# Attention and gated-FFN kernel: filler work redistributed between pairs, gate bursts moved earlier, layer-norm and weight-merge steps held behind the pending normalisation

A Trainium2 kernel in raw Bass for eight cores, reviewed for correctness before it was run.

## The reference

~~~python
import numpy as np
import jax
import jax.numpy as jnp
def _softmax(x, axis=-1):
    return jax.nn.softmax(x, axis=axis)
def _gelu(x):
    return jax.nn.gelu(x, approximate=True)
def _silu(x):
    return jax.nn.silu(x)
def _sigmoid(x):
    return jax.nn.sigmoid(x)
def _layernorm(x, axis=-1, eps=1e-5):
    m = jnp.mean(x, axis=axis, keepdims=True)
    v = jnp.var(x, axis=axis, keepdims=True)
    return (x - m) / jnp.sqrt(v + eps)
def _scatter_add(tgt, idx, src, axis=0):
    return tgt.at[idx].add(src)
def _segment_sum(src, seg, n):
    return jax.ops.segment_sum(src, seg, n)
kernel_name = 'mk_recurrent_d1_jaxref_1024_9c03bb'
def setup_inputs(seed: int = 0):
    np.random.seed(seed)
    _w = jnp.asarray
    def _L0_attn_setup():
        import jax, jax.numpy as jnp
        import numpy as np
        EMBED_DIM = 1024
        NUM_HEADS = 16
        HEAD_DIM = EMBED_DIM // NUM_HEADS
        BATCH = 2
        SEQ = 2048
        key = jax.random.key(seed)
        ks = jax.random.split(key, 9)
        f16 = jnp.float16
        def w(k):
            return (jax.random.normal(k, (EMBED_DIM, EMBED_DIM), dtype=jnp.float32) * 0.02).astype(f16)
        def b(k):
            return (jax.random.normal(k, (EMBED_DIM,), dtype=jnp.float32) * 0.02).astype(f16)
        hidden = (jax.random.normal(ks[0], (BATCH, SEQ, EMBED_DIM), dtype=jnp.float32) * 0.5).astype(f16)
        return {'hidden_states': hidden, 'wq': w(ks[1]), 'bq': b(ks[2]), 'wk': w(ks[3]), 'bk': b(ks[4]), 'wv': w(ks[5]), 'bv': b(ks[6]), 'wo': w(ks[7]), 'bo': b(ks[8])}
    _L0_attn_in = _L0_attn_setup()
    def _L0_ffn_setup():
        import jax, jax.numpy as jnp
        import numpy as np
        R = 64
        key = jax.random.key(seed)
        k1, k2, k3 = jax.random.split(key, 3)
        B, S, D_IN, D_OUT = (8, 4096, 1024, 1024)
        x = jax.random.normal(k1, (B, S, D_IN), dtype=jnp.float32)
        weight = jax.random.normal(k2, (D_OUT, D_IN), dtype=jnp.float32) * (1.0 / np.sqrt(D_IN))
        disha = jax.random.normal(k3, (R, D_OUT), dtype=jnp.float32) * 0.01
        return {'x': x, 'weight': weight, 'disha': disha}
    _L0_ffn_in = _L0_ffn_setup()
    _d = {
        "L0_attn_hidden_states": _L0_attn_in["hidden_states"],
        "L0_attn_wq": _L0_attn_in["wq"],
        "L0_attn_bq": _L0_attn_in["bq"],
        "L0_attn_wk": _L0_attn_in["wk"],
        "L0_attn_bk": _L0_attn_in["bk"],
        "L0_attn_wv": _L0_attn_in["wv"],
        "L0_attn_bv": _L0_attn_in["bv"],
        "L0_attn_wo": _L0_attn_in["wo"],
        "L0_attn_bo": _L0_attn_in["bo"],
        "L0_ffn_weight": _L0_ffn_in["weight"],
        "L0_ffn_disha": _L0_ffn_in["disha"],
    }
    _x0 = _d["L0_attn_hidden_states"]
    _d["L0_attn_hidden_states"] = jax.random.normal(jax.random.fold_in(jax.random.key(seed), 1), (8, 2048, 1024), dtype=_x0.dtype)
    del _x0
    return _d
def reference(L0_attn_hidden_states, L0_attn_wq, L0_attn_bq, L0_attn_wk, L0_attn_bk, L0_attn_wv, L0_attn_bv, L0_attn_wo, L0_attn_bo, L0_ffn_weight, L0_ffn_disha):
    def _L0_attn_ref(hidden_states, wq, bq, wk, bk, wv, bv, wo, bo):
        import jax, jax.numpy as jnp
        import numpy as np
        EMBED_DIM = 1024
        NUM_HEADS = 16
        HEAD_DIM = EMBED_DIM // NUM_HEADS
        BATCH = 2
        SEQ = 2048
        B, T, E = hidden_states.shape
        H, D = (NUM_HEADS, HEAD_DIM)
        scaling = jnp.asarray(D ** (-0.5), dtype=hidden_states.dtype)
        def shape_heads(x):
            return x.reshape(B, T, H, D).transpose(0, 2, 1, 3)
        q = shape_heads((hidden_states @ wq.T + bq) * scaling)
        k = shape_heads(hidden_states @ wk.T + bk)
        v = shape_heads(hidden_states @ wv.T + bv)
        scores = jnp.einsum('bhtd,bhsd->bhts', q, k)
        mask = jnp.triu(jnp.full((T, T), -10000.0, dtype=jnp.float32), k=1)
        attn = jax.nn.softmax(scores.astype(jnp.float32) + mask, axis=-1).astype(jnp.float16)
        out = jnp.einsum('bhts,bhsd->bhtd', attn, v)
        out = out.transpose(0, 2, 1, 3).reshape(B, T, E)
        return out @ wo.T + bo
    def _L0_ffn_ref(x, weight, disha):
        import jax, jax.numpy as jnp
        import numpy as np
        R = 64
        result = jnp.einsum('bsd,od->bso', x, weight)
        r = disha.shape[0]
        pooled = x.reshape(*x.shape[:-1], x.shape[-1] // r, r).sum(axis=-2)
        return result + pooled @ disha
    x = L0_attn_hidden_states
    xn = _layernorm(x, axis=-1)
    s = _L0_attn_ref(xn, L0_attn_wq, L0_attn_bq, L0_attn_wk, L0_attn_bk, L0_attn_wv, L0_attn_bv, L0_attn_wo, L0_attn_bo)
    g = _silu(_L0_ffn_ref(xn, L0_ffn_weight, L0_ffn_disha))
    x = x + s * g
    return x
~~~

## The kernel before

This version passed the check below.

~~~python
import numpy as np
import concourse.bass as bass
import concourse.mybir as mybir
from concourse.bass_utils import run_bass_kernel_spmd
from contextlib import ExitStack
F32 = mybir.dt.float32
F16 = mybir.dt.float16
AF = mybir.ActivationFunctionType
ALU = mybir.AluOpType
T, E, H, D = 2048, 1024, 16, 64
NP = 128
NTT = T // NP
ECH = E // NP
NTC = 4
NPAIR = H // 2
MM_US = 0.2155
EXP_SET = "natural_log_exp_and_others"
def batches():
    out, u = [], 0
    for tc in range(NTC):
        for p in range(NPAIR):
            for sc in range(0, 4 * tc + 4, 2):
                out.append((tc, p, [(u + i, sc + i, max(0, sc + i - 4 * tc) * NP) for i in range(2)]))
                u += 2
    return out
def fillers(tc):
    n = 4 * tc
    K = [[("K", t, p), ("Q", t, p)] for t in (tc, tc + 1) for p in range(NPAIR)]
    v0, v1 = ([("V", tt, h) for tt in range(n, n + 4)] for h in range(2))
    if tc == 3:
        o = [("O", tt, h) for tt in range(12) for h in range(2)]
        return [K[2] + K[3], K[4] + K[5], K[6] + K[7] + v1[:1], v1[1:3], v1[3:] + o[:3], o[3:10], o[10:17], o[17:]]
    q = [K[1] if tc == 0 else v0, K[2] + v1[:1], K[3] + v1[1:2], K[4] + v1[2:], K[5], K[6], K[7], K[8] + K[9]]
    if tc == 2:
        v3 = [("V", tt, 0) for tt in range(12, 16)]
        q = q[:5] + [q[5] + v3[:1], q[6] + v3[1:3], v3[3:] + q[7]]
    for i in range(4):
        q[i].append(("LN", n + 4 + i))
        q[i + 1].append(("T", n + 4 + i))
    for i in range(16):
        if i // 2 == 4 * tc + (i // 2) % 4:
            q[(4 if tc == 0 else 0) + i // 2 % 4].append(("WEFF", i))
    return q
GATES = {(1, 5): (0, 1), (1, 6): (2, 3), (1, 7): (4, 5), (2, 2): (6, 7), (2, 7): (8, 9), (3, 0): (10, 11),
         (3, 2): (12, 13), (3, 3): (14, 15)}
WEIGHT = {"T": 2, "LN": 0, "WEFF": 0}
def weight(w):
    return WEIGHT.get(w[0], ECH)
def schedule():
    order, due, tiles = [], [], []
    now = [0.0]
    burst = [False]
    bs = batches()
    def later(us, *token):
        due.append((now[0] + us, len(due), token))
    def advance(us):
        now[0] += us
        for d in sorted(x for x in due if x[0] <= now[0]):
            if not (burst[0] and d[2][0] in ("LNR", "LNA", "XL")):
                due.remove(d)
                order.append(d[2])
    def tile(kind, *which):
        n = len(tiles)
        tiles.append((kind,) + which)
        return n
    def evict(n):
        kind = tiles[n][0]
        order.append(("EV", n) + tiles[n])
        if kind == "Q" and tiles[n][1] * 8 + tiles[n][2] + 3 < 32:
            order.append(("WQK", tiles[n][1] * 8 + tiles[n][2] + 3))
        if kind == "V" and tiles[n][1:] == (NTT - 1, 1):
            order.append(("BO",))
        if kind == "O":
            tt, h = tiles[n][1:]
            wait = max([0.0] + [x[0] - now[0] for x in due if x[2][0] == "NRM"])
            later(wait, "OM", n, tt, h)
            later(wait + 2.2, "ST", tt, h)
            if h == 1 and tt + 2 < 12:
                later(wait + 2.2, "XR", tt + 2)
            if (tt, h) == (3, 1):
                order.append(("XF",))
    def whole(kind, *which):
        n = tile(kind, *which)
        if kind == "T":
            order.append(("T", n) + which)
            advance(0.6)
        else:
            order.append(("MM", n, 0, ECH))
            advance(ECH * MM_US)
        evict(n)
    def ln(tt):
        order.append(("LNS", tt))
        later(2.5, "LNR", tt)
        later(4.0, "LNA", tt)
        if tt + 2 < NTT:
            later(5.5, "XL", tt + 2)
    order += [("LNS", 0), ("LNR", 0), ("LNA", 0), ("LNS", 1), ("LNR", 1), ("LNS", 2), ("LNR", 2)]
    for tt in range(4):
        whole("T", tt)
        if tt < 3:
            order.append(("LNA", tt + 1))
        if tt == 0:
            order += [("LNS", 3), ("LNR", 3)]
        if tt > 0:
            whole("V", tt - 1, 0)
    whole("V", 3, 0)
    order += [("XL", 4), ("XL", 5), ("WL", 0), ("WL", 1)]
    whole("K", 0, 0)
    whole("Q", 0, 0)
    cur = [None, 0]
    def fill(q, count):
        done = 0
        while done < count and (q or cur[0] is not None):
            if cur[0] is None:
                w = q.pop(0)
                if w[0] == "LN":
                    ln(w[1])
                    continue
                if w[0] == "WEFF":
                    order.append(w)
                    if w[1] + 2 < 2 * ECH:
                        order.append(("WL", w[1] + 2))
                    continue
                if w[0] == "T":
                    for d in sorted(x for x in due if x[2][0] in ("LNR", "LNA") and x[2][1] == w[1]):
                        due.remove(d)
                        order.append(d[2])
                    whole(*w)
                    done += 2
                    continue
                cur[0], cur[1] = tile(*w), 0
            n, a = cur
            b = min(ECH, a + count - done)
            order.append(("MM", n, a, b))
            advance((b - a) * MM_US)
            done += b - a
            cur[1] = b
            if b == ECH:
                evict(n)
                cur[0] = None
        return done
    def gate(tts):
        done = fill([], ECH)
        order.append(("SILU",))
        burst[0] = True
        for tt in tts:
            for h in range(2):
                whole("G", tt, h)
        burst[0] = False
        order.append(("EXP",))
        if tts == (14, 15):
            order.append(("WO",))
        return done
    def needed(q, want):
        done = 0
        while any(w in q for w in want) or (cur[0] is not None and tiles[cur[0]] in want):
            done += fill(q, ECH - cur[1] if cur[0] is not None else ECH)
        return done
    lag = []
    def values(b):
        tc, p, units = bs[b]
        order.append(("PV", b))
        advance(sum(2 * (512 - off) for _, _, off in units) / 2400)
        if units[1][1] == 4 * tc + 3:
            k = tc * 8 + p
            order.append(("LNK", k))
            if k < 31:
                later(2.3, "NRM", k)
            return tc, p
        return None
    xb = [(tt, h) for tt in range(12, 16) for h in range(2)]
    q, over = [], 0
    for tc in range(NTC):
        if tc == 3:
            order += [("XR", 0), ("XR", 1)]
        slots = fillers(tc)
        for p in range(NPAIR):
            mine = [b for b, x in enumerate(bs) if x[:2] == (tc, p)]
            over += needed(q, [("K", tc, p), ("Q", tc, p)])
            q += slots[p]
            quota = sum(weight(w) for w in slots[p]) - over
            act = [sum(0.22 + 2 * (512 - off) * 0.83e-3 for _, _, off in bs[b][2]) for b in mine]
            own = [sum(3 * (512 - off) / 2400 for _, _, off in bs[b][2]) + 0.2 for b in mine]
            before = (tc, p - 1) if p else (tc - 1, 7)
            if before not in GATES and before[0] >= 0:
                act[1] += 2.0
            level = (sum(own) + max(quota, 0) * MM_US) / sum(act)
            share = [max(0.0, level * a - o) / MM_US for a, o in zip(act, own)]
            scale = max(quota, 0) / sum(share)
            due_by, emitted = 0.0, 0
            for i, b in enumerate(mine):
                units = bs[b][2]
                order.extend([("S", b), ("E", b, 0)])
                advance(sum(512 - off for _, _, off in units) / 2400 + 0.2)
                lag.append(b)
                end = None
                if len(lag) > 2:
                    c, r, old = bs[lag[0]]
                    for u, sc, _ in old:
                        emitted += needed(q, [("V", sc, r // 4)])
                    end = values(lag.pop(0))
                order.append(("E", b, 1))
                if tc == 3 and p >= 6 and units[0][1] in ((2, 6, 10, 14) if p == 6 else (0, 2, 6, 8)):
                    order.append(("XB",) + xb.pop(0))
                if end in GATES:
                    emitted += gate(GATES[end])
                due_by += share[i] * scale
                want = int(due_by + 0.5) - emitted
                if want > 0:
                    emitted += fill(q, want)
            over = emitted - quota
    fill(q, 10000)
    assert not q
    last = [tile("O", tt, h) for tt in range(12, 16) for h in range(2)]
    values(lag.pop(0))
    for n in last[:2]:
        order.append(("MM", n, 0, ECH - 1))
    values(lag.pop(0))
    for n in last[2:4]:
        order.append(("MM", n, 0, ECH - 1))
    order.append(("NRM", 31))
    advance(100.0)
    for n in last[:4]:
        order.append(("MM", n, ECH - 1, ECH))
    for i, n in enumerate(last):
        if i >= 4:
            order.append(("MM", n, 0, ECH))
        order.append(("EV", n) + tiles[n])
        order.append(("ST",) + tiles[n][1:])
    assert not due and not xb
    return order, tiles
def build_program():
    nc = bass.Bass("TRN2", target_bir_lowering=False)
    x_d = nc.dram_tensor("x", [T, E], F16, kind="ExternalInput").ap()
    wqk_d = nc.dram_tensor("wqk", [NPAIR, NP, 2 * ECH * NP], F16, kind="ExternalInput").ap()
    wv_d = nc.dram_tensor("wv", [2, NP, ECH, 512], F16, kind="ExternalInput").ap()
    wo_d = nc.dram_tensor("wo", [NP, ECH, E], F16, kind="ExternalInput").ap()
    wT_d = nc.dram_tensor("wT", [E, E], F32, kind="ExternalInput").ap()
    disha_d = nc.dram_tensor("disha", [64, E], F32, kind="ExternalInput").ap()
    bqk_d = nc.dram_tensor("bqk", [NP, 2 * ECH], F16, kind="ExternalInput").ap()
    bv_d = nc.dram_tensor("bv", [1, E], F16, kind="ExternalInput").ap()
    bo_d = nc.dram_tensor("bo", [1, E], F16, kind="ExternalInput").ap()
    tri_d = nc.dram_tensor("tri", [NP, NP], F16, kind="ExternalInput").ap()
    eye_d = nc.dram_tensor("eye", [NP, NP], F16, kind="ExternalInput").ap()
    out_d = nc.dram_tensor("out", [T, E], F32, kind="ExternalOutput").ap()
    base = (nc.sbuf_base + 31) // 32 * 32
    top = nc.sbuf_top
    used = 0
    def at(name, shape, dtype, off=None):
        nonlocal used
        per = int(np.prod(shape[1:])) * mybir.dt.size(dtype)
        if off is None:
            off = used
            used += (per + 31) // 32 * 32
        assert base + off + per <= top, (name, off, per, top - base)
        return nc.alloc_sbuf_tensor_at(name, shape, dtype, offset=base + off)
    KT = at("KT", [NP, ECH, T], F16)
    Vp = at("Vp", [NP, NTT, NPAIR, 192], F16)
    XG = at("XG", [NP, NTT + 1, ECH, NP], F16)
    o_QA = used
    QA = [at(f"QA{i}", [NP, ECH, 512], F16) for i in range(NTC - 1)]
    o_weff = used
    Weff = at("Weff", [NP, ECH, E], F16)
    o_wv = used
    wv = at("wv_sb", [NP, 2, ECH, 512], F16)
    wo = at("wo_sb", [NP, ECH, E], F16, o_weff)
    QA.append(at("QA3", [NP, ECH, 512], F16, o_wv))
    esb = [at(f"esb{i}", [NP, 512], F32, o_wv + 8192 + 2048 * i) for i in range(4)]
    o_wqk = used
    wqk = [at(f"wqk{i}", [NP, 2, ECH, NP], F16) for i in range(3)]
    o_PT = used
    PT = [at(f"PT{i}", [NP, 2, 512], F16) for i in range(6)]
    Rb = [at(f"Rb{i}", [NP, 512], F32) for i in range(2)]
    xin = [at(f"xin{i}", [NP, E], F16) for i in range(2)]
    xn = at("xn", [NP, E], F16)
    tri = at("tri_sb", [NP, NP], F16)
    eye = at("eye_sb", [NP, NP], F16)
    o_bvo = used
    bvb = at("bvb", [NP, E], F16)
    bob = at("bob", [NP, E], F16, o_bvo)
    st6 = [at(f"st6_{i}", [NP, 12], F32) for i in range(2)]
    mv = [at(f"mv_{i}", [NP, 2], F32) for i in range(2)]
    lnv = [at(f"lnv_{i}", [NP, 1], F32) for i in range(2)]
    rstd = [at(f"rstd_{i}", [NP, 1], F32) for i in range(2)]
    neg2 = at("neg2", [NP, 1], F32)
    epsc = at("epsc", [NP, 1], F32)
    bqk16 = at("bqk16", [NP, 2 * ECH], F16)
    bqk = at("bqk", [NP, 2 * ECH], F32)
    xfirst = [at(f"xfirst{i}", [NP, E], F16, o_PT + 2048 * i) for i in range(4)]
    wbuf = [at(f"wbuf{i}", [NP, 512], F32, o_QA + 2 * 8192 + 2048 * i) for i in range(2)]
    D2 = at("D2", [NP, E], F32, o_QA + 2 * 8192 + 4096)
    xlast = [at(f"xlast{i}", [NP, E], F16, o_QA + 2048 * i) for i in range(4)]
    elast = [at(f"elast{i}", [NP, 512], F32, o_wqk + 2048 * i if i < 6 else o_QA + 8192 + 2048 * (i - 6))
             for i in range(8)]
    tlast = [at(f"tlast{i}", [NP, 512], F32, o_PT + 2048 * i) for i in range(6)]
    ORDER, TILES = schedule()
    BS = batches()
    UNITS = [(u, tc, p, sc, off) for tc, p, units in BS for u, sc, off in units]
    masks = list(np.cumsum([1 if sc >= 4 * tc else 0 for _, tc, _, sc, _ in UNITS]))
    nth, seen = [], {}
    for t in TILES:
        nth.append(seen.get(t[0], 0))
        seen[t[0]] = nth[-1] + 1
    o_nth = {t[1:]: nth[n] for n, t in enumerate(TILES) if t[0] == "O"}
    BY_DVE = [27, 31]
    BY_POOL = [24, 25, 26, 28, 29, 30]
    tile_no = {t: n for n, t in enumerate(TILES)}
    def bank_of(n):
        k = n - (len(TILES) - 8)
        if k < 0 or k >= 6:
            return n % 2
        return (n % 2) if k < 2 else 2 + (k - 2)
    with ExitStack() as ctx:
        e = ctx.enter_context
        PSS = e(nc.psum_tensor("PSS", [NP, 4, 512], F32))
        PSO = e(nc.psum_tensor("PSO", [NP, 2, 512], F32))
        PSF = e(nc.psum_tensor("PSF", [NP, 2, 512], F32))
        sem = lambda n: e(nc.semaphore(n))
        s_eye, s_tri, s_bqk16, s_bv, s_bo, s_d2 = (sem(n) for n in ("s_eye", "s_tri", "s_bqk16", "s_bv", "s_bo", "s_d2"))
        s_wv = [sem(f"s_wv{i}") for i in range(2)]
        s_wo = sem("s_wo")
        s_wqk = [sem(f"s_wqk{i}") for i in range(3)]
        s_wt = [sem(f"s_wt{i}") for i in range(2)]
        s_xf = [sem(f"s_xf{i}") for i in range(4)]
        s_x = [sem(f"s_x{i}") for i in range(2)]
        s_ones, s_cst, s_cst0, s_weff = sem("s_ones"), sem("s_cst"), sem("s_cst0"), sem("s_weff")
        s_st, s_mv, s_ln, s_rstd, s_xn = (sem(n) for n in ("s_st", "s_mv", "s_ln", "s_rstd", "s_xn"))
        s_xl = sem("s_xl")
        s_tile = sem("s_tile")
        s_ev = {k: sem(f"s_ev{k}") for k in "TVKQGO"}
        s_s, s_exp, s_mask, s_pv = sem("s_s"), sem("s_exp"), sem("s_mask"), sem("s_pv")
        s_lnl, s_rb, s_nrm = sem("s_lnl"), sem("s_rb"), sem("s_nrm")
        s_mul, s_add, s_addp, s_bog, s_xb = (sem(n) for n in ("s_mul", "s_add", "s_addp", "s_bog", "s_xb"))
        s_out = [sem(f"s_out{i}") for i in range(4)]
        s_outlast = sem("s_outlast")
        block = e(nc.Block())
        def ps(n):
            b = bank_of(n)
            return PSF[:, b, :] if b < 2 else PSS[:, b - 2, :]
        psT = [PSF.ap().bitcast(F16)[:, i, :] for i in range(2)]
        tri2 = bass.AP(tri.ap().tensor, tri.ap().offset, [list(tri.ap().ap[0]), [0, 2], [1, NP]])
        def out_buffer(m):
            return esb[m % 4] if m < 24 else elast[m - 24]
        def keys(tc, ec):
            return XG[:, 4 * tc + 1:4 * tc + 5, ec, :]
        @block.sync
        def sync_program(sp):
            sp.dma_start(out=xfirst[0][:], in_=x_d[0:NP, :]).then_inc(s_xf[0], 16)
            sp.dma_start(out=eye[:], in_=eye_d).then_inc(s_eye, 16)
            for tt in range(1, 3):
                sp.dma_start(out=xfirst[tt][:], in_=x_d[tt * NP:(tt + 1) * NP, :]).then_inc(s_xf[tt], 16)
            sp.dma_start(out=wv[:, 0], in_=wv_d[0]).then_inc(s_wv[0], 16)
            sp.dma_start(out=xfirst[3][:], in_=x_d[3 * NP:4 * NP, :]).then_inc(s_xf[3], 16)
            sp.dma_start(out=bvb[:], in_=bv_d.to_broadcast([NP, E])).then_inc(s_bv, 16)
            sp.dma_start(out=bqk16[:], in_=bqk_d).then_inc(s_bqk16, 16)
            sp.dma_start(out=tri[:], in_=tri_d).then_inc(s_tri, 16)
            for c in range(3):
                sp.dma_start(out=wqk[c][:], in_=wqk_d[c].rearrange(
                    "p (a e o) -> p a e o", a=2, e=ECH)).then_inc(s_wqk[c], 16)
                if c == 1:
                    sp.dma_start(out=wv[:, 1], in_=wv_d[1]).then_inc(s_wv[1], 16)
            for t in ORDER:
                if t[0] == "WQK":
                    c = t[1]
                    sp.wait_ge(s_tile, tile_no["Q", (c - 3) // 8, (c - 3) % 8] + 1)
                    sp.dma_start(out=wqk[c % 3][:], in_=wqk_d[c % 8].rearrange(
                        "p (a e o) -> p a e o", a=2, e=ECH)).then_inc(s_wqk[c % 3], 16)
                elif t[0] == "XL" and t[1] >= 4:
                    tt = t[1]
                    if tt >= 6:
                        sp.wait_ge(s_xn, tt - 1)
                    sp.dma_start(out=xin[tt % 2][:], in_=x_d[tt * NP:(tt + 1) * NP, :]).then_inc(s_x[tt % 2], 16)
                elif t[0] == "WL":
                    i, ec, h = t[1], t[1] // 2, t[1] % 2
                    if i == 0:
                        sp.dma_start(out=D2[0:64, :], in_=disha_d).then_inc(s_d2, 16)
                        sp.dma_start(out=D2[64:128, :], in_=disha_d).then_inc(s_d2, 16)
                    if i >= 2:
                        sp.wait_ge(s_weff, i - 1)
                    sp.dma_start(out=wbuf[h][:], in_=wT_d[ec * NP:(ec + 1) * NP, h * 512:(h + 1) * 512]).then_inc(
                        s_wt[h], 16)
                elif t[0] == "BO":
                    sp.wait_ge(s_ev["V"], 2 * NTT)
                    sp.dma_start(out=bob[:], in_=bo_d.to_broadcast([NP, E])).then_inc(s_bo, 16)
                elif t[0] == "WO":
                    sp.wait_ge(s_tile, tile_no["G", NTT - 1, 1] + 1)
                    sp.dma_start(out=wo[:], in_=wo_d).then_inc(s_wo, 16)
                elif t[0] == "XR":
                    tt = t[1]
                    if tt < 2:
                        sp.wait_ge(s_xn, 15 + tt)
                    else:
                        sp.wait_ge(s_add, 2 * tt - 2)
                    sp.dma_start(out=xin[tt % 2][:], in_=x_d[tt * NP:(tt + 1) * NP, :]).then_inc(s_x[tt % 2], 16)
                elif t[0] == "XF":
                    sp.wait_ge(s_tile, tile_no["O", 3, 1] + 1)
                    for i in range(4):
                        sp.dma_start(out=xlast[i][:], in_=x_d[(12 + i) * NP:(13 + i) * NP, :]).then_inc(s_xl, 16)
                elif t[0] == "ST":
                    _, tt, h = t
                    m = o_nth[tt, h]
                    if m < 24:
                        sp.wait_ge(s_add, m + 1)
                    elif m in BY_DVE:
                        sp.wait_ge(s_add, 24 + BY_DVE.index(m) + 1)
                    else:
                        sp.wait_ge(s_addp, BY_POOL.index(m) + 1)
                    sp.dma_start(out=out_d[tt * NP:(tt + 1) * NP, h * 512:(h + 1) * 512],
                                 in_=out_buffer(m)[:]).then_inc(s_out[m % 4] if m < 24 else s_outlast, 16)
            for i in range(4):
                sp.wait_ge(s_out[i], 16 * len(range(i, 24, 4)))
            sp.wait_ge(s_outlast, 16 * 8)
        @block.tensor
        def tensor_program(pe):
            pe.wait_ge(s_eye, 16)
            def bank_free(n):
                if n >= 2 and bank_of(n) < 2:
                    before = n - 2 if n < len(TILES) - 2 else n - 6
                    pe.wait_ge(s_ev[TILES[before][0]], nth[before] + 1)
            for t in ORDER:
                if t[0] == "T":
                    _, n, tt = t
                    pe.wait_ge(s_xn, tt + 1)
                    bank_free(n)
                    for j in range(ECH):
                        ins = pe.transpose(psT[n % 2][:, j * NP:(j + 1) * NP], xn[:, j * NP:(j + 1) * NP], eye[:])
                    ins.then_inc(s_tile, 1)
                elif t[0] == "MM":
                    _, n, a, b = t
                    kind, i, j = TILES[n]
                    if a == 0:
                        bank_free(n)
                        if kind == "V":
                            pe.wait_ge(s_ev["T"], i + 1)
                            pe.wait_ge(s_wv[j], 16)
                        elif kind in "KQ":
                            pe.wait_ge(s_ev["T"], 4 * i + 4)
                            pe.wait_ge(s_wqk[(8 * i + j) % 3], 16 * ((8 * i + j) // 3 + 1))
                        elif kind == "G":
                            pe.wait_ge(s_weff, 2 * ECH)
                        else:
                            pe.wait_ge(s_nrm, 8 * (i // 4) + 8 - (b < ECH))
                            pe.wait_ge(s_wo, 16)
                            if bank_of(n) >= 2:
                                pe.wait_ge(s_exp, len(UNITS))
                    elif kind == "O" and i >= 12:
                        pe.wait_ge(s_nrm, 32)
                    for ec in range(a, b):
                        if kind == "V":
                            l, r = XG[:, i + 1, ec, :], wv[:, j, ec, :]
                        elif kind == "K":
                            l, r = wqk[(8 * i + j) % 3][:, 0, ec, :], keys(i, ec)
                        elif kind == "Q":
                            l, r = wqk[(8 * i + j) % 3][:, 1, ec, :], keys(i, ec)
                        elif kind == "G":
                            l, r = XG[:, i + 1, ec, :], Weff[:, ec, j * 512:(j + 1) * 512]
                        else:
                            l, r = QA[i // 4][:, ec, i % 4 * NP:(i % 4 + 1) * NP], wo[:, ec, j * 512:(j + 1) * 512]
                        ins = pe.matmul(ps(n), l, r, start=ec == 0, stop=ec == ECH - 1)
                    if b == ECH:
                        ins.then_inc(s_tile, 1)
                elif t[0] == "S":
                    tc, p, units = BS[t[1]]
                    if units[0][1] == 0:
                        pe.wait_ge(s_ev["K"], 8 * tc + p + 1)
                        pe.wait_ge(s_ev["Q"], 8 * tc + p + 1)
                    for i, (u, sc, off) in enumerate(units):
                        if u >= 2:
                            pe.wait_ge(s_exp, u - 1)
                        for h in range(2):
                            ins = pe.matmul(PSS[:, 2 * i + h, off:512],
                                            KT[64 * h:64 * h + 64, p, sc * NP:(sc + 1) * NP],
                                            QA[tc][64 * h:64 * h + 64, p, off:512], start=True, stop=True)
                        ins.then_inc(s_s, 1)
                elif t[0] == "PV":
                    tc, p, units = BS[t[1]]
                    for u, sc, off in units:
                        if sc >= 4 * tc:
                            pe.wait_ge(s_mask, int(masks[u]))
                        else:
                            pe.wait_ge(s_exp, u + 1)
                        if sc == 0 and u > 0:
                            pe.wait_ge(s_nrm, 8 * tc + p)
                        pe.wait_ge(s_ev["V"], nth[tile_no["V", sc, p // 4]] + 1)
                        if u == 0:
                            pe.wait_ge(s_ones, 1)
                        first, last = sc == 0, sc == 4 * tc + 3
                        pe.matmul(PSO[:, 0, off:512], Vp[:, sc, p, 0:128], PT[u % 6][:, 0, off:512],
                                  start=first, stop=last)
                        pe.matmul(PSO[:, 1, off:512], Vp[:, sc, p, 64:192], PT[u % 6][:, 1, off:512],
                                  start=first, stop=last).then_inc(s_pv, 1)
        @block.vector
        def vector_program(dve):
            for t in ORDER:
                if t[0] == "LNS":
                    tt = t[1]
                    if tt < 4:
                        x = xfirst[tt]
                        dve.wait_ge(s_xf[tt], 16)
                    else:
                        x = xin[tt % 2]
                        dve.wait_ge(s_x[tt % 2], 16 * (tt // 2 - 1))
                    if tt >= 2:
                        dve.wait_ge(s_mv, tt - 1)
                    dve.bn_stats(st6[tt % 2][:, 0:6], x[:, 0:512]).then_inc(s_st, 1)
                    dve.bn_stats(st6[tt % 2][:, 6:12], x[:, 512:1024]).then_inc(s_st, 1)
                    dve.wait_ge(s_st, 2 * tt + 2)
                    if tt >= 2:
                        dve.wait_ge(s_xn, tt - 1)
                    dve.bn_aggr(mv[tt % 2][:], st6[tt % 2][:]).then_inc(s_mv, 1)
                elif t[0] == "LNA":
                    tt = t[1]
                    dve.wait_ge(s_rstd, tt + 1)
                    if tt >= 1:
                        dve.wait_ge(s_tile, tile_no["T", tt - 1] + 1)
                    x = xfirst[tt] if tt < 4 else xin[tt % 2]
                    dve.tensor_scalar(xn[:], x[:], mv[tt % 2][:, 0:1], rstd[tt % 2][:],
                                      ALU.subtract, ALU.mult).then_inc(s_xn, 1)
                elif t[0] == "WEFF":
                    ec, h = t[1] // 2, t[1] % 2
                    c = slice(h * 512, (h + 1) * 512)
                    if t[1] == 0:
                        dve.wait_ge(s_d2, 32)
                    dve.wait_ge(s_wt[h], 16 * (ec + 1))
                    dve.tensor_add(Weff[:, ec, c], wbuf[h][:], D2[:, c]).then_inc(s_weff, 1)
                elif t[0] == "EV" and t[2] == "T" and t[3] >= 4:
                    _, n, _, tt = t
                    dve.wait_ge(s_tile, n + 1)
                    dve.tensor_copy(XG[:, tt + 1, :, :].rearrange("p a b -> p (a b)"), psT[n % 2]).then_inc(s_ev["T"], 1)
                elif t[0] == "EV" and t[2] == "V":
                    _, n, _, tt, h = t
                    if tt + h == 0:
                        dve.wait_ge(s_bv, 16)
                    dve.wait_ge(s_tile, n + 1)
                    v = Vp[:, tt, 4 * h:4 * h + 4, :]
                    v = bass.AP(v.tensor, v.offset, [list(v.ap[0]), [192, 4], [128, 2], [1, 64]])
                    dve.tensor_tensor(v, ps(n).rearrange("p (a b c) -> p a b c", a=4, b=2),
                                      bvb[:, h * 512:(h + 1) * 512].rearrange("p (a b c) -> p a b c", a=4, b=2),
                                      ALU.add).then_inc(s_ev["V"], 1)
                elif t[0] == "EV" and t[2] in "KQ":
                    _, n, kind, tc, p = t
                    if kind == "K" and tc + p == 0:
                        dve.wait_ge(s_bqk16, 16)
                        dve.tensor_copy(bqk[:], bqk16[:]).then_inc(s_cst, 1)
                        dve.wait_ge(s_cst, 1)
                    dve.wait_ge(s_tile, n + 1)
                    if kind == "K":
                        dve.tensor_scalar(KT[:, p, tc * 512:(tc + 1) * 512], ps(n), bqk[:, p:p + 1], None,
                                          ALU.add).then_inc(s_ev["K"], 1)
                    else:
                        if tc == 2 and p == 0:
                            dve.wait_ge(s_weff, 2 * ECH)
                        dve.tensor_scalar(QA[tc][:, p, :], ps(n), bqk[:, 8 + p:9 + p], None,
                                          ALU.add).then_inc(s_ev["Q"], 1)
                elif t[0] == "EV" and t[2] == "O":
                    _, n, _, tt, h = t
                    m = nth[n]
                    c = slice(h * 512, (h + 1) * 512)
                    g = XG[:, tt, 4 * h:4 * h + 4, :].rearrange("p a b -> p (a b)")
                    dve.wait_ge(s_tile, n + 1)
                    dve.wait_ge(s_ev["G"], 2 * tt + h + 1)
                    if m < 24:
                        if m == 0:
                            dve.wait_ge(s_bo, 16)
                        if m >= 4:
                            dve.wait_ge(s_out[m % 4], 16 * (m // 4))
                        dve.tensor_tensor(esb[m % 4][:], ps(n), bob[:, c], ALU.add).then_inc(s_ev["O"], 1)
                    else:
                        if m == 30:
                            dve.wait_ge(s_addp, 2)
                        t_m = tlast[(m - 24) % 6]
                        dve.tensor_tensor(t_m[:], ps(n), g, ALU.mult).then_inc(s_ev["O"], 1)
                        if m in BY_DVE:
                            dve.wait_ge(s_ev["O"], m + 1)
                            dve.wait_ge(s_xb, m - 23)
                            dve.tensor_tensor(out_buffer(m)[:], out_buffer(m)[:], t_m[:], ALU.add).then_inc(s_add, 1)
                elif t[0] == "OM":
                    _, n, tt, h = t
                    m = nth[n]
                    c = slice(h * 512, (h + 1) * 512)
                    g = XG[:, tt, 4 * h:4 * h + 4, :].rearrange("p a b -> p (a b)")
                    dve.wait_ge(s_ev["O"], m + 1)
                    dve.tensor_tensor(esb[m % 4][:], esb[m % 4][:], g, ALU.mult).then_inc(s_mul, 1)
                    dve.wait_ge(s_mul, m + 1)
                    dve.wait_ge(s_x[tt % 2], 16 * (6 + tt // 2 + 1))
                    dve.tensor_tensor(esb[m % 4][:], esb[m % 4][:], xin[tt % 2][:, c], ALU.add).then_inc(s_add, 1)
                elif t[0] == "NRM":
                    k = t[1]
                    tc, p = k // 8, k % 8
                    dve.wait_ge(s_rb, k + 1)
                    dve.tensor_tensor(QA[tc][0:64, p, :], PSO[0:64, 0, :], Rb[k % 2][0:64, :], ALU.mult)
                    dve.tensor_tensor(QA[tc][64:128, p, :], PSO[64:128, 1, :], Rb[k % 2][64:128, :],
                                      ALU.mult).then_inc(s_nrm, 1)
        @block.scalar
        def scalar_program(act):
            act.preload_act_table_set(EXP_SET)
            act.wait_ge(s_cst0, 1)
            for t in ORDER:
                if t[0] == "LNR":
                    tt = t[1]
                    act.wait_ge(s_mv, tt + 1)
                    if tt >= 2:
                        act.wait_ge(s_xn, tt - 1)
                    act.activation(lnv[tt % 2][:], mv[tt % 2][:, 1:2], AF.Ln, bias=epsc[:]).then_inc(s_ln, 1)
                    act.wait_ge(s_ln, tt + 1)
                    act.activation(rstd[tt % 2][:], lnv[tt % 2][:], AF.Exp, scale=-0.5).then_inc(s_rstd, 1)
                elif t[0] == "SILU":
                    act.preload_act_table(AF.Silu)
                elif t[0] == "EXP":
                    act.preload_act_table_set(EXP_SET)
                elif t[0] == "EV" and t[2] == "G":
                    _, n, _, tt, h = t
                    act.wait_ge(s_tile, n + 1)
                    g = XG[:, tt, 4 * h:4 * h + 4, :].rearrange("p a b -> p (a b)")
                    act.activation(g, ps(n), AF.Silu).then_inc(s_ev["G"], 1)
                elif t[0] == "EV" and t[2] == "T" and t[3] < 4:
                    _, n, _, tt = t
                    act.wait_ge(s_tile, n + 1)
                    act.activation(XG[:, tt + 1, :, :].rearrange("p a b -> p (a b)"), psT[n % 2],
                                   AF.Copy).then_inc(s_ev["T"], 1)
                elif t[0] == "E":
                    tc, p, units = BS[t[1]]
                    u, sc, off = units[t[2]]
                    act.wait_ge(s_s, u + 1)
                    if u >= 6:
                        act.wait_ge(s_pv, u - 5)
                    act.activation(PT[u % 6][:, :, off:512], PSS[:, 2 * t[2]:2 * t[2] + 2, off:512],
                                   AF.Exp, bias=neg2[:], scale=0.125).then_inc(s_exp, 1)
                elif t[0] == "LNK":
                    k = t[1]
                    tc, p = k // 8, k % 8
                    act.wait_ge(s_pv, sum(8 * (4 * c + 4) for c in range(tc)) + (p + 1) * (4 * tc + 4))
                    if k >= 2:
                        act.wait_ge(s_nrm, k - 1)
                    R = Rb[k % 2]
                    act.activation(R[0:64, :], PSO[64:128, 0, :], AF.Ln)
                    act.activation(R[64:128, :], PSO[0:64, 1, :], AF.Ln).then_inc(s_lnl, 1)
                    act.wait_ge(s_lnl, k + 1)
                    act.activation(R[:], R[:], AF.Exp, scale=-1.0).then_inc(s_rb, 1)
        @block.gpsimd
        def gpsimd_program(pool):
            pool.memset(neg2[:], -2.0)
            pool.memset(epsc[:], 1e-5).then_inc(s_cst0, 1)
            pool.memset(Vp[:, :, :, 64:128].rearrange("p t q c -> p (t q) c"), 1.0).then_inc(s_ones, 1)
            pool.wait_ge(s_tri, 16)
            for t in ORDER:
                if t[0] == "S":
                    tc, p, units = BS[t[1]]
                    for u, sc, off in units:
                        if sc >= 4 * tc:
                            pool.wait_ge(s_exp, u + 1)
                            a = PT[u % 6][:, :, off:off + NP]
                            pool.tensor_tensor(a, a, tri2, ALU.mult).then_inc(s_mask, 1)
                elif t[0] == "XB":
                    _, tt, h = t
                    m = o_nth[tt, h]
                    c = slice(h * 512, (h + 1) * 512)
                    if m == 24:
                        pool.wait_ge(s_bo, 16)
                        pool.wait_ge(s_xl, 64)
                        pool.wait_ge(s_tile, tile_no["Q", 3, 7] + 1)
                    if m == 30:
                        pool.wait_ge(s_tile, tile_no["O", 7, 1] + 1)
                    pool.wait_ge(s_ev["G"], 2 * tt + h + 1)
                    g = XG[:, tt, 4 * h:4 * h + 4, :].rearrange("p a b -> p (a b)")
                    pool.tensor_tensor(out_buffer(m)[:], bob[:, c], g, ALU.mult).then_inc(s_bog, 1)
                    pool.wait_ge(s_bog, m - 23)
                    pool.tensor_tensor(out_buffer(m)[:], out_buffer(m)[:], xlast[tt - 12][:, c],
                                       ALU.add).then_inc(s_xb, 1)
                elif t[0] == "EV" and t[2] == "O":
                    _, n, _, tt, h = t
                    m = nth[n]
                    if m in BY_POOL:
                        pool.wait_ge(s_ev["O"], m + 1)
                        pool.tensor_tensor(out_buffer(m)[:], out_buffer(m)[:], tlast[(m - 24) % 6][:],
                                           ALU.add).then_inc(s_addp, 1)
    return nc
def make_inputs(inputs):
    f16 = np.float16
    x = np.asarray(inputs["L0_attn_hidden_states"])
    wq = np.asarray(inputs["L0_attn_wq"])
    wk = np.asarray(inputs["L0_attn_wk"])
    wv = np.asarray(inputs["L0_attn_wv"])
    wo = np.asarray(inputs["L0_attn_wo"])
    bq = np.asarray(inputs["L0_attn_bq"])
    bk = np.asarray(inputs["L0_attn_bk"])
    bv = np.asarray(inputs["L0_attn_bv"])
    bo = np.asarray(inputs["L0_attn_bo"])
    w = np.asarray(inputs["L0_ffn_weight"])
    disha = np.asarray(inputs["L0_ffn_disha"])
    def by_pair(a):
        return a.reshape(NPAIR, NP, ECH, NP).transpose(0, 3, 2, 1)
    def by_row(a):
        return np.ascontiguousarray(a.reshape(E, ECH, NP).transpose(2, 1, 0))
    common = dict(
        wqk=np.ascontiguousarray(np.stack([by_pair(wk), by_pair(wq)], axis=2)).reshape(NPAIR, NP, 2 * ECH * NP),
        wv=np.ascontiguousarray(by_row(wv).reshape(NP, ECH, 2, 512).transpose(2, 0, 1, 3)), wo=by_row(wo),
        wT=np.ascontiguousarray(w.T.astype(np.float32)),
        disha=np.ascontiguousarray(disha.astype(np.float32)),
        bqk=np.ascontiguousarray(np.concatenate([bk.reshape(ECH, NP).T, bq.reshape(ECH, NP).T], axis=1)),
        bv=np.ascontiguousarray(bv.reshape(1, E)),
        bo=np.ascontiguousarray(bo.reshape(1, E)),
        tri=np.triu(np.ones((NP, NP), dtype=f16)),
        eye=np.eye(NP, dtype=f16),
    )
    return [dict(x=np.ascontiguousarray(x[b]), **common) for b in range(8)]
def kernel(**inputs):
    in_maps = make_inputs(inputs)
    nc = build_program()
    res = run_bass_kernel_spmd(nc, in_maps, core_ids=list(range(8)))
    return np.stack([res.results[b]["out"] for b in range(8)], axis=0)
~~~

## The change

The static schedule is rebalanced so that the tensor engine has even filler work beside the softmax. Projection tiles and four gate bursts move earlier, and the output-projection tiles are spread over the last five pairs of the final chunk. Vector work that is not urgent (layer-norm statistics and apply, weight merge, and the loads tied to them) is held while a softmax normalisation is pending, so the normalisation that frees the PV accumulators is not delayed. One more tile is fed to the tensor engine before each gate burst, the Pool precomputation of the last rows is spread out, and the large ones-memset waits until the first layer-norm tiles are done.

~~~diff
--- before.py
+++ after.py
@@ -28,10 +28,14 @@
     K = [[("K", t, p), ("Q", t, p)] for t in (tc, tc + 1) for p in range(NPAIR)]
     v0, v1 = ([("V", tt, h) for tt in range(n, n + 4)] for h in range(2))
     if tc == 3:
         o = [("O", tt, h) for tt in range(12) for h in range(2)]
-        return [K[2] + K[3], K[4] + K[5], K[6] + K[7] + v1[:1], v1[1:3], v1[3:] + o[:3], o[3:10], o[10:17], o[17:]]
-    q = [K[1] if tc == 0 else v0, K[2] + v1[:1], K[3] + v1[1:2], K[4] + v1[2:], K[5], K[6], K[7], K[8] + K[9]]
+        return [K[2] + K[3] + K[4], K[5] + K[6] + K[7] + v1[:1], v1[1:2], v1[2:] + o[:1], o[1:7], o[7:13], o[13:19],
+                o[19:]]
+    if tc == 0:
+        q = [K[1] + K[2], K[3] + v1[:1], K[4] + v1[1:2], K[5] + v1[2:], K[6], K[7], K[8], K[9]]
+    else:
+        q = [v0, K[2] + v1[:1], K[3] + v1[1:2], K[4] + v1[2:], K[5], K[6], K[7], K[8] + K[9]]
     if tc == 2:
         v3 = [("V", tt, 0) for tt in range(12, 16)]
         q = q[:5] + [q[5] + v3[:1], q[6] + v3[1:3], v3[3:] + q[7]]
     for i in range(4):
@@ -40,10 +44,10 @@
     for i in range(16):
         if i // 2 == 4 * tc + (i // 2) % 4:
             q[(4 if tc == 0 else 0) + i // 2 % 4].append(("WEFF", i))
     return q
-GATES = {(1, 5): (0, 1), (1, 6): (2, 3), (1, 7): (4, 5), (2, 2): (6, 7), (2, 7): (8, 9), (3, 0): (10, 11),
-         (3, 2): (12, 13), (3, 3): (14, 15)}
+GATES = {(1, 5): (0, 1), (1, 6): (2, 3), (1, 7): (4, 5), (2, 2): (6, 7), (2, 6): (8, 9), (2, 7): (10, 11),
+         (3, 1): (12, 13), (3, 2): (14, 15)}
 WEIGHT = {"T": 2, "LN": 0, "WEFF": 0}
 def weight(w):
     return WEIGHT.get(w[0], ECH)
 def schedule():
@@ -55,11 +59,14 @@
         due.append((now[0] + us, len(due), token))
     def advance(us):
         now[0] += us
         for d in sorted(x for x in due if x[0] <= now[0]):
-            if not (burst[0] and d[2][0] in ("LNR", "LNA", "XL")):
-                due.remove(d)
-                order.append(d[2])
+            if burst[0] and d[2][0] in ("LNR", "LNA", "XL"):
+                continue
+            if d[2][0] in ("LNS", "LNA", "WEFF", "WL", "XL") and any(x[2][0] == "NRM" for x in due):
+                continue
+            due.remove(d)
+            order.append(d[2])
     def tile(kind, *which):
         n = len(tiles)
         tiles.append((kind,) + which)
         return n
@@ -88,13 +95,14 @@
             order.append(("MM", n, 0, ECH))
             advance(ECH * MM_US)
         evict(n)
     def ln(tt):
-        order.append(("LNS", tt))
-        later(2.5, "LNR", tt)
-        later(4.0, "LNA", tt)
+        wait = max([0.0] + [x[0] - now[0] for x in due if x[2][0] == "NRM"])
+        later(wait, "LNS", tt)
+        later(wait + 2.5, "LNR", tt)
+        later(wait + 4.0, "LNA", tt)
         if tt + 2 < NTT:
-            later(5.5, "XL", tt + 2)
+            later(wait + 5.5, "XL", tt + 2)
     order += [("LNS", 0), ("LNR", 0), ("LNA", 0), ("LNS", 1), ("LNR", 1), ("LNS", 2), ("LNR", 2)]
     for tt in range(4):
         whole("T", tt)
         if tt < 3:
@@ -116,14 +124,14 @@
                 if w[0] == "LN":
                     ln(w[1])
                     continue
                 if w[0] == "WEFF":
-                    order.append(w)
+                    later(0.0, *w)
                     if w[1] + 2 < 2 * ECH:
-                        order.append(("WL", w[1] + 2))
+                        later(0.01, "WL", w[1] + 2)
                     continue
                 if w[0] == "T":
-                    for d in sorted(x for x in due if x[2][0] in ("LNR", "LNA") and x[2][1] == w[1]):
+                    for d in sorted(x for x in due if x[2][0] in ("LNS", "LNR", "LNA") and x[2][1] == w[1]):
                         due.remove(d)
                         order.append(d[2])
                     whole(*w)
                     done += 2
@@ -199,12 +207,12 @@
                     for u, sc, _ in old:
                         emitted += needed(q, [("V", sc, r // 4)])
                     end = values(lag.pop(0))
                 order.append(("E", b, 1))
-                if tc == 3 and p >= 6 and units[0][1] in ((2, 6, 10, 14) if p == 6 else (0, 2, 6, 8)):
+                if tc == 3 and (p, i) in ((5, 2), (5, 5), (6, 0), (6, 3), (6, 6), (7, 1), (7, 3), (7, 5)):
                     order.append(("XB",) + xb.pop(0))
                 if end in GATES:
-                    emitted += gate(GATES[end])
+                    emitted += fill(q, ECH) + gate(GATES[end])
                 due_by += share[i] * scale
                 want = int(due_by + 0.5) - emitted
                 if want > 0:
                     emitted += fill(q, want)
@@ -640,8 +648,9 @@
         @block.gpsimd
         def gpsimd_program(pool):
             pool.memset(neg2[:], -2.0)
             pool.memset(epsc[:], 1e-5).then_inc(s_cst0, 1)
+            pool.wait_ge(s_xn, 4)
             pool.memset(Vp[:, :, :, 64:128].rearrange("p t q c -> p (t q) c"), 1.0).then_inc(s_ones, 1)
             pool.wait_ge(s_tri, 16)
             for t in ORDER:
                 if t[0] == "S":
~~~

## The check

The check is the build for the chip, then a run in the instruction-level simulator with its race detector on. The run must end, and the outputs must be finite and agree with the reference within bounds. The ways it can end:

A. it passes
B. a data race: two accesses to the same memory (SBUF, PSUM or DRAM) that nothing orders, a PSUM bank conflict among them
C. a semaphore race: a wait that different increments can meet, or an increment or clear that is not ordered with a wait and can change what the wait sees
D. deadlock or hang: instructions wait on each other for ever, whether the build finds the cycle, the simulator stops, or the run times out
E. NaN or inf turns up in an output or on the way
F. wrong values: finite, but they differ from the reference by more than the check allows
G. a read of memory that was never written or still holds another tile's data, or an access out of bounds
H. the build refuses the kernel: no space, an operand or instruction that the hardware rules do not allow, or a check of the builder such as low-precision accumulation
I. the chip stops the program with an error

## The review, before the run

The engines all walk one `ORDER` list. The risks are therefore a token placed so that two engines wait on each other, and a buffer overwritten before its last reader in PE order.

**G overwriting XG.** G(tt) writes `XG[:, tt]`, which holds the transposed row block tt-1. V(tt-1,·), K/Q of that chunk and G(tt-1) must therefore precede it on PE; ACT's `wait_ge(s_tile, n + 1)` then orders the write. Each pair ends with `emitted == quota`, so its slot is drained of weighted tiles.
- Gate (2,6) runs in pair (2,7) at i=1. K/Q(2,7) and V(8,1) are done.
- Gate (2,7) runs in (3,0). V(9,1) and V(10,1) are done.
- Gate (3,1) runs in (3,2). G(13) needs V(12,1) and K/Q(3,7), and both are in slot (3,1).
- Gate (3,2) runs in (3,3). G(15) needs V(14,1), which is only in that pair's own slot. This is the tightest place.

**Pair (3,3) in numbers.** The queue is V(14,1), V(15,1), O(0,0), and quota is 24. own sums to 10.88 and act to 15.84, so level ≈ 1.013 and share[0] ≈ 3.2, giving three matmuls at i=0. `fill(q, ECH)` then emits 5 of V(14,1) and 3 of V(15,1), and the gate's `fill([], ECH)` finishes V(15,1). V(14,1) therefore precedes G(15). O(0,0) does not start before the burst. Had it started there, it would wait on `s_wo`, which needs G(15,1), and PE would hang.

**LNS, LNR, LNA order.** LNR is not held by the new NRM rule, so an LNS held for 2.5 us would fall behind its LNR and could block ACT. LN items carry no weight, so they are left over and popped at i=0 of the next pair, when no NRM is due. The next `advance` emits LNS, because `values` advances before it adds an NRM. The shortest pairs take about 5 us, so two NRMs never overlap. T also forces LNS, LNR and LNA out in order.

**XL ahead of LNA.** This does happen. In pair (0,1), LNA(4) is held, then NRM(0) and XL(6) leave in one `advance`. SP waits at `s_xn` until LNA(4), which the following T(4) forces. Nothing PE or DVE needs in between sits behind XL on SP.

**WEFF/WL.** WL(i+2) is due 0.01 us after WEFF(i), and consecutive slots are at least two tiles apart. All 16 are merged by about pair (1,4), before the first G and before the Q(2,0) eviction that waits on `s_weff`.

**NRM against the first PV of the next pair.** An EV on DVE between that PV and the NRM would deadlock. The fill at i=1 is 12 or more matmuls in chunk 0, about 10 or more in chunk 2, and 14 to 16 in (3,4)–(3,7), or a gate burst. NRM falls due at 2.3 us, so it leaves before any such EV.

**XB on Pool.** In (3,5) the fill reaches 5, then 21, so O(3,1) and `XF` leave at i=1, before XB 24 at (5,2). Pool's `s_xl` wait does not block a mask that XF depends on. XB 30 at (7,3) waits for O(7,1), which is in slot (3,6). Eight positions match eight entries of `xb`.

**Aliases.** `esb` over `wv[:, 1]`: V(15,1) precedes O(0,0). `QA3` over `wv[:, 0]`: V(15,0) precedes Q(3,0). `bob` over `bvb` waits `s_ev["V"]` 32. `elast` over `wqk` waits Q(3,7). All hold.

**Banks and tile count.** The set of tiles is unchanged, so the total and the `bank_of` logic are too.

**Ones memset.** `s_xn` ≥ 4 depends on Pool only through `s_cst0`, which is raised first. The first PV still waits `s_ones`, and V evictions write other columns.

**ACT tables.** LNR stays out of bursts, so it never runs under the Silu set.

Numerics and shapes are untouched. The least trust goes to the dependence of (3,3) on computed shares.

A 0.88, B 0.03, C 0.01, D 0.05, E 0.005, F 0.015, G 0.005, H 0.004, I 0.001

Forecast: A

## The result

The version passed the check. It also gave the right result on a Trainium2 chip.

## An earlier try

An earlier version of this change deadlocked:

~~~text
DeadlockException: Deadlock detected!
simulate(): machine quiescent with 5 timeline(s) still parked — deadlock:
  core 0 I-246: parked on SemWait { wait: SyncWait { sync_type: semaphore, id: 145, ant_name: Some("s_add"), wait_mode: sem_ge_imm, wait_value: Some(1), wait_reg: None }, receive_overhead_ns: 0 }
  core 0 I-3614: parked on SemWait { wait: SyncWait { sync_type: semaphore, id: 108, ant_name: Some("s_wo"), wait_mode: sem_ge_imm, wait_value: Some(16), wait_reg: None }, receive_overhead_ns: 12 }
  core 0 I-5061: parked on SemWait { wait: SyncWait { sync_type: semaphore, id: 130, ant_name: Some("s_tile"), wait_mode: sem_ge_imm, wait_value: Some(141), wait_reg: None }, receive_overhead_ns: 11 }
  core 0 I-6367: parked on SemWait { wait: SyncWait { sync_type: semaphore, id: 130, ant_name: Some("s_tile"), wait_mode: sem_ge_imm, wait_value: Some(142), wait_reg: None }, receive_overhead_ns: 4 }
  core 0 I-6857: parked on SemWait { wait: SyncWait { sync_type: semaphore, id: 138, ant_name: Some("s_exp"), wait_mode: sem_ge_imm, wait_value: Some(253), wait_reg: None }, receive_overhead_ns: 8 }
  Core 0: PE waits for SP, SP waits for DVE, DVE waits for PE.
[cut]
~~~

From that version to this one:

~~~diff
--- before.py
+++ after.py
@@ -29,7 +29,7 @@
     v0, v1 = ([("V", tt, h) for tt in range(n, n + 4)] for h in range(2))
     if tc == 3:
         o = [("O", tt, h) for tt in range(12) for h in range(2)]
-        return [K[2] + K[3] + K[4], K[5] + K[6] + K[7] + v1[:1], v1[1:3], v1[3:] + o[:1], o[1:7], o[7:13], o[13:19],
+        return [K[2] + K[3] + K[4], K[5] + K[6] + K[7] + v1[:1], v1[1:2], v1[2:] + o[:1], o[1:7], o[7:13], o[13:19],
                 o[19:]]
     if tc == 0:
         q = [K[1] + K[2], K[3] + v1[:1], K[4] + v1[1:2], K[5] + v1[2:], K[6], K[7], K[8], K[9]]
~~~

## Which parts matter

Each of these was run through the same check:

- the change without its part at lines 32 to 33 (from `return [K[2] + K[3], K[4] + K[5], K[6] + K[7] + v1[:1], v1[1:3], v1[3:`) of the kernel before: passed the check
- the change without its part at lines 92 to 96 (from `order.append(("LNS", tt))`) of the kernel before: passed the check
- the change without its part at lines 203 to 644 (from `if tc == 3 and p >= 6 and units[0][1] in ((2, 6, 10, 14) if p == 6 els`) of the kernel before: passed the check

## Why

**The last gate burst and O(0,0).** This is the riskiest place, and the earlier try decides it. Gate `(3, 2): (14, 15)` fires at i=1 of pair (3,3), because `lag` keeps two batches waiting. It runs `emitted += fill(q, ECH) + gate(GATES[end])`, and `gate` first finishes any started tile with `fill([], ECH)`. An O tile waits for `pe.wait_ge(s_wo, 16)`, but `order.append(("WO",))` comes after the burst.

The passing version has V(14,1), V(15,1), O(0,0) in this slot. Quota 24 gives a level of about 1.013 and 3 matmuls at i=0. Five then finish V(14,1), three start V(15,1), and the gate finishes it. O(0,0) comes after WO. Any count from 0 to 8 at i=0 is safe here.

The earlier try had V(14,1) one slot sooner, so this slot held V(15,1), O(0,0). Quota 16 gives 2 at i=0, then 6 of V(15,1), 2 of O(0,0), and 6 more inside the gate. Code order per engine:
- PE has O(0,0), then G(14) and G(15).
- SP has ST(0,0), due 2.2 us after the eviction and so appended during the burst, then WO.
- DVE has the eviction of O(0,0), then its OM.

PE waits for `s_wo` from SP. SP waits for `s_add` 1 from DVE. DVE waits for `s_tile` 141 from PE. Before O(0,0) come 16 T, 32 V, 64 K/Q and 28 G tiles, 140 in all, so 141 is O(0,0) itself. Without the ST, WO would still wait for G(15,1), which is behind O(0,0) on PE.

**XG used again.** G(tt) overwrites `XG[:, tt]`, which holds block tt-1. Its readers must come earlier on PE; the `act.wait_ge(s_tile, n + 1)` of the eviction then orders the write. Gate (3,1) needs K/Q(3,7) and V(12,1) before G(13), and slot (3,1) has them. Gate (3,2) needs V(14,1) before G(15), by the count above.

**What the left-out runs show.** Restoring the old `ln` passed, so the pass does not depend on holding LNS back. Restoring the old XB places, the gate without the extra fill, and the early ones memset, all in one run, also passed. The last agrees with the code: `s_ones` still orders the first PV, and the V evictions write other columns.

The run with the old slot lists passed too, and this is the awkward one. If only those lines went back, slot (3,2) holds K/Q(3,6), K/Q(3,7), V(12,1) with quota 40. Five matmuls come at i=0, then 8, then 3 in the gate, 16 in all. K(3,7), Q(3,7) and V(12,1) would then follow G(13) and read a block already replaced by SiLU output.

By the count they resume only at i=3. The S there waits for exps that follow the burst on ACT, so the reads are ordered and the race detector would have nothing to report. The wrong rows would reach the output through an attention term averaged over many keys, multiplied by the gate and added to x, so the error may stay inside the bounds. That is inference; no error size is printed.

**Not settled.** That run means a pass here is weak evidence for the XG order; the order rests on the count. Moving the gates alone, and any other mix of parts, is not run. The held-back WEFF and WL were not left out on their own.

## On a chip

The chip run also gave the right result, so for these inputs the values do not rest on the simulator alone. The skill's ScalarE page says a function missing from the active table set gives wrong results without a fault; the code keeps LNR out of the Silu bursts with `burst[0]`. Whether the rebalanced schedule is faster is not shown.

## The review in hindsight

The review was right. The deciding step was working pair (3,3) through in numbers: 3 matmuls at i=0, then 5 of V(14,1) and 3 of V(15,1), with the gate finishing V(15,1). It also wrote "Had it started there, it would wait on `s_wo`, which needs G(15,1), and PE would hang." The earlier try hung in that state; its printed loop passed through the ST wait on SP before WO was reached.

It named "the dependence of (3,3) on computed shares" as least trusted but did not work out the margin. Any count from 0 to 8 at i=0 keeps O(0,0) behind the burst. Only 0 would have done so in the earlier list.

Its statement that G(13) needs V(12,1) and K/Q(3,7) in slot (3,1) follows from the code. The run with the old lists shows that the check may not enforce it, so the pass confirms that statement less than it seems to.

## What to carry to other kernels

When a static schedule starts more filler work ahead of a fixed event, count which tile is in progress at the event, and check that the tile does not wait for something the event itself releases. Work out the range of counts that stays safe as well as the one that happens: moving one tile between slots was the difference between a deadlock and a pass here. For a buffer reused in place, list its readers by program order. A passing run with a part left out does not prove the order when an ordered read of replaced data could stay within the bounds.
